# A change to a kernel

A Trainium2 kernel in raw Bass. Each change is traced through the code before it is run; then its result is given, and at the end why.

## The inputs

The reference program's inputs, by name, type and shape:

~~~text
L0_attn_x: float32 [1, 2048, 256]
L0_attn_W_qkv: float32 [256, 768]
L0_attn_W_o: float32 [256, 256]
L0_ffn_w_gate_up: float32 [2048, 256]
L0_ffn_w_proj: float32 [256, 1024]
L1_attn_Wq: float32 [256, 256]
L1_attn_bq: float32 [256]
L1_attn_Wk: float32 [256, 256]
L1_attn_bk: float32 [256]
L1_attn_Wv: float32 [256, 256]
L1_attn_bv: float32 [256]
L1_attn_Wo: float32 [256, 256]
L1_attn_bo: float32 [256]
L1_ffn_w_gate: float32 [256, 1024]
L1_ffn_w_up: float32 [256, 1024]
L1_ffn_w_down: float32 [1024, 256]
~~~

## The kernel

This version passes the check below. Parts that the changes do not touch are left out, as marked.

~~~python
from collections import namedtuple
from contextlib import ExitStack
import numpy as np
import concourse.bass as bass
from concourse import mybir
F32 = mybir.dt.float32
F32R = mybir.dt.float32r
BF16 = mybir.dt.bfloat16
ALU = mybir.AluOpType
ACT = mybir.ActivationFunctionType
AX = mybir.AxisListType
P = 128
TOK = 2048
D = 256
NT = TOK // P
BLK = 512
NB = TOK // BLK
TPB = BLK // P
KD = D // P
HEADS = 16
HD = D // HEADS
HID = 4 * D
# ... lines 23 to 25 left out
HG = 4
NG = HEADS // HG
VW = 32
NPAIR = HEADS // 2
HALF = P // 2
Q_PARTS = (0, 0, 1)
K_PARTS = (0, 1, 0)
SECS = len(Q_PARTS)
XROW = 2 * HD
MROWS = 3
# ... lines 36 to 38 left out
def ds(a, n):
    return bass.ds(a, n)
def named(g, nc, prefix, names):
    sems = [nc.alloc_semaphore(name=f"{prefix}_{n}") for n in names.split()]
# ... lines 43 to 56 left out
def is_first(b):
    return isinstance(b, int) and b == 0
def is_last(b):
    return isinstance(b, int) and b == NB - 1
LN_SEMS = "stat aggr var rstd xn tr xhi xlo"
def dve_stats(e, g, s, b):
    for j in range(TPB):
        ins = e.bn_stats(g.stats[:, j, :], g.x[:, ds(b * TPB + j, 1), :].rearrange("p a d -> p (a d)"))
    ins.then_inc(s.stat, 1)
    e.wait_ge(s.stat, b + 1)
    e.tensor_copy(g.fence[:, 0:1], g.stats[:, 0, 0:1])
    for j in range(TPB):
        ins = e.bn_aggr(g.mv[:, j, :], g.stats[:, j, :])
    ins.then_inc(s.aggr, 1)
    e.wait_ge(s.aggr, b + 1)
    e.tensor_scalar(g.var[:, :], g.mv[:, :, 1], LN_EPS, None, ALU.add).then_inc(s.var, 1)
def dve_normalise(e, g, s, b):
    e.wait_ge(s.rstd, b + 1)
    if not is_first(b):
        e.wait_ge(s.tr, b)
    for j in range(TPB):
        ins = e.tensor_scalar(g.xn[:, j, :], g.x[:, ds(b * TPB + j, 1), :].rearrange("p a d -> p (a d)"),
                              g.mv[:, j, 0:1], g.rstd[:, j:j + 1], ALU.subtract, ALU.mult)
    ins.then_inc(s.xn, 1)
def dve_layernorm(e, g, s, b):
    dve_stats(e, g, s, b)
    dve_normalise(e, g, s, b)
def pool_rstd(e, g, s, b):
    e.wait_ge(s.var, b + 1)
    e.tensor_tensor(g.rstd[:, :], g.var[:, :], g.mhalf[:, :], ALU.pow).then_inc(s.rstd, 1)
def pe_transpose(e, g, s, b, src, bank=0):
    for k in range(KD):
# ... lines 89 to 102 stand in the diff
    with ExitStack() as ctx:
        s = named(g, nc, "set", "cst xin w0 w1 w2 wb ab sums sc big neg mag wh df done misc")
        raw = ctx.enter_context(nc.sbuf_tensor("set_raw", [P, NW], F32))
        wb = ctx.enter_context(nc.sbuf_tensor("set_wb", [P, NW], BF16))
        ab = ctx.enter_context(nc.sbuf_tensor("set_abs", [P, NW], BF16))
        ones = ctx.enter_context(nc.sbuf_tensor("set_ones", [P, P], BF16))
# ... lines 109 to 115 left out
        def _(e):
# ... lines 117 to 127 left out
        def _(e):
# ... lines 129 to 132 left out
            for c in range(n):
                cs = slice(c * C, (c + 1) * C)
                e.wait_ge(s.wh, c + 1)
                e.tensor_tensor(what[:, c % SL, :], what[:, c % SL, :], wb[:, cs], ALU.subtract).then_inc(s.df, 1)
                e.wait_ge(s.df, c + 1)
                e.tensor_tensor(g.wt[:, cs], wb[:, cs], what[:, c % SL, :], ALU.add).then_inc(s.done, 1)
            e.wait_ge(s.done, n)
        @block.scalar
        def _(e):
            for c in range(n):
# ... lines 143 to 145 left out
                e.activation(wb[:, c * C:(c + 1) * C], raw[:, c * C:(c + 1) * C], ACT.Copy).then_inc(s.wb, 1)
# ... lines 147 to 149 left out
        def _(e):
# ... lines 151 to 158 left out
        def _(e):
            e.wait_ge(s.cst, 16)
            e.tensor_copy(g.identb[:, :], g.ident[:, :])
            e.tensor_copy(ones[:, :], g.cst[:, P + BLK:2 * P + BLK]).then_inc(s.cst, 1)
            for c in range(n):
                cs = slice(c * C, (c + 1) * C)
                h = c % SL
                e.wait_ge(s.sums, c + 1)
                e.tensor_scalar(sc[:, cs], g.ps[:, c % 4, :], 1.0 / GROUP, 1e-8, ALU.mult, ALU.max).then_inc(s.sc, 1)
                if c >= SL:
                    e.wait_ge(s.done, c - SL + 1)
                e.tensor_scalar(what[:, h, :], wb[:, cs], 0.0, 2.0, ALU.is_gt, ALU.mult).then_inc(s.neg, 1)
                e.wait_ge(s.sc, c + 1)
                e.scalar_tensor_tensor(out=mag[:, h, :], in0=sc[:, cs], scalar=257.0 / 512.0, in1=ab[:, cs],
                                       op0=ALU.mult, op1=ALU.is_lt).then_inc(s.big, 1)
                e.wait_ge(s.big, c + 1)
                e.tensor_tensor(mag[:, h, :], mag[:, h, :], sc[:, cs], ALU.mult).then_inc(s.mag, 1)
                e.wait_ge(s.mag, c + 1)
                e.wait_ge(s.neg, c + 1)
                e.scalar_tensor_tensor(out=what[:, h, :], in0=what[:, h, :], scalar=-1.0, in1=mag[:, h, :],
                                       op0=ALU.add, op1=ALU.mult).then_inc(s.wh, 1)
# ... lines 180 to 182 left out
def split_phase(nc, g, name, splits, loads=(), small=()):
    with ExitStack() as ctx:
        s = named(g, nc, name, "w hi lo sm")
        C = 1024
        block = ctx.enter_context(nc.Block())
        def pieces():
# ... lines 189 to 193 left out
        def _(e):
            fetch(e, s.w, loads)
            for dst, src in small:
                e.dma_start(dst, src).then_inc(s.sm, 16)
            if small:
                e.wait_ge(s.sm, 16 * len(small))
        @block.scalar
        def _(e):
            for i, c, m in pieces():
                if loads and i == len(splits) - len(loads) and c == 0:
                    e.wait_ge(s.w, 16 * len(loads))
                raw, hi, _ = splits[i]
                e.activation(hi[:, c:c + m], raw[:, c:c + m], ACT.Copy).then_inc(s.hi, 1)
        @block.vector
        def _(e):
            for q, (i, c, m) in enumerate(pieces()):
                raw, hi, lo = splits[i]
                e.wait_ge(s.hi, q + 1)
                e.tensor_tensor(lo[:, c:c + m], raw[:, c:c + m], hi[:, c:c + m].bitcast(F32), ALU.subtract).then_inc(s.lo, 1)
            e.wait_ge(s.lo, q + 1)
def ffn_phase(nc, g, name, ternary, out=None, ahead=()):
# ... lines 215 to 217 left out
    with ExitStack() as ctx:
        s = named(g, nc, name, names)
        def sb(n, shape, dt):
            return ctx.enter_context(nc.sbuf_tensor(f"{name}_{n}", shape, dt))
        g.xh, g.xl = sb("xh", [P, KD, BLK], F32R), sb("xl", [P, KD, BLK], F32R)
# ... lines 223 to 244 left out
        xp, hp = [g.xh, g.xl], [hh, hl]
        block = ctx.enter_context(nc.Block())
        @block.tensor
        def _(e):
            def gate_up(b, c):
# ... lines 250 to 255 left out
                for half in range(2):
                    col = half * HID + c * P
                    for k in range(KD):
                        if c == 0 and half == 0:
                            e.wait_ge(s.xlo, b * KD + k + 1)
                        for q, (w, x) in enumerate(terms):
                            ins = e.matmul(g.ps[:, slots[c] + half, :], w_up[w][:, k, col:col + P], xp[x][:, k, :],
                                           start=k == 0 and q == 0, stop=k == KD - 1 and q == len(terms) - 1)
                ins.then_inc(s.gu, 1)
            def down(b, u, tiles=range(TPB)):
# ... lines 266 to 268 left out
                for j in tiles:
                    todo = [(i, w, x) for i in range(GCH) for w, x in terms]
                    for q, (i, w, x) in enumerate(todo):
                        ins = e.matmul(g.ps[:, 6 + j // 2, (j % 2) * D:(j % 2 + 1) * D], hp[x][:, u, i, j * P:(j + 1) * P],
# ... lines 273 to 276 left out
            def squares(b):
                e.wait_ge(s.sqc, b * NCH + NCH)
                for j in range(TPB):
                    for u in range(2):
                        ins = e.matmul(g.ps[:, 4, j:j + 1], ssq[:, u, j * P:(j + 1) * P], g.one_col[:, :],
                                       start=j == 0 and u == 0, stop=u == 1, skip_group_check=True)
                ins.then_inc(s.sqs, 1)
            def transposes(b):
                e.wait_ge(s.xn, b + 1)
                if not is_first(b):
                    if ternary and not (isinstance(b, int) and b == 1):
                        e.wait_ge(s.ms, b - 1)
                    if not ternary:
                        e.wait_ge(s.mul, b * NCH - 3)
                pe_transpose(e, g, s, b, lambda j, k: g.xn[:, j, k * P:(k + 1) * P], TB)
# ... lines 292 to 317 left out
        def _(e):
# ... lines 319 to 365 left out
        def _(e):
# ... lines 367 to 377 left out
            PAIRS = [(0, 1), (0, 2), (0, 3), (1, 2), (1, 3), (2, 3)]
            def choose(b, u, i):
                un = b * 2 + u
                if i == 0:
                    e.wait_ge(s.abs, b * NCH + u * GCH + GCH)
                if i < 2:
                    for q in range(3 * i, 3 * i + 3):
                        ins = e.tensor_tensor(win[:, q, :], ab[:, u, PAIRS[q][0], :], ab[:, u, PAIRS[q][1], :], ALU.is_ge)
# ... lines 386 to 392 left out
                else:
                    e.wait_ge(s.sum, un + 1)
# ... lines 395 to 397 left out
                    e.tensor_tensor(rank[:, 3, :], rank[:, 3, :], win[:, 5, :], ALU.add).then_inc(s.rank, 1)
                    e.wait_ge(s.rank, un + 1)
                    for m, (bound, op) in enumerate([(1.5, ALU.is_gt), (0.5, ALU.is_gt), (-0.5, ALU.is_gt), (1.5, ALU.is_lt)]):
                        e.scalar_tensor_tensor(out=ab[:, u, m, :], in0=rank[:, m, :], scalar=bound, in1=h32[:, u, m, :],
                                               op0=op, op1=ALU.mult).then_inc(s.keep, 1)
            def mean_squares(b):
                e.wait_ge(s.sqs, b + 1)
                e.tensor_scalar(ms[:, :], g.ps[:, 4, 0:TPB], 4.0 / HID, 4.0 * RMS_EPS, ALU.mult, ALU.add).then_inc(s.ms, 1)
            def residual(b):
# ... lines 407 to 409 left out
                for j in range(TPB):
                    xt = g.x[:, ds(b * TPB + j, 1), :].rearrange("p a d -> p (a d)")
                    ins = e.scalar_tensor_tensor(out=xt, in0=g.ps[:, 6 + j // 2, (j % 2) * D:(j % 2 + 1) * D],
                                                 scalar=inv[:, j:j + 1] if ternary else 0.5, in1=xt, op0=ALU.mult, op1=ALU.add)
                ins.then_inc(s.res, 1)
# ... lines 415 to 452 left out
        def _(e):
            def lo(b, c):
                e.wait_ge(s.hhi, b * NCH + c + 1)
                e.tensor_tensor(hl[:, c // GCH, c % GCH, :], hs[:, c // GCH, c % GCH, :],
                                hh[:, c // GCH, c % GCH, :].bitcast(F32), ALU.subtract).then_inc(s.hlo, 1)
            def sum_squares(b, u):
                for i in range(1, GCH):
                    n = b * NCH + u * GCH + i
                    e.wait_ge(s.sq, n + 1)
                    if i == 1:
                        if u == 0 and not is_first(b):
                            e.wait_ge(s.sqs, b)
                        e.tensor_tensor(ssq[:, u, :], sq[:, 0, :], sq[:, 1, :], ALU.add).then_inc(s.sqc, 2)
                    else:
                        e.wait_ge(s.sqc, n)
                        e.tensor_tensor(ssq[:, u, :], ssq[:, u, :], sq[:, i % 2, :], ALU.add).then_inc(s.sqc, 1)
# ... lines 469 to 492 left out
        if out is not None:
            @block.sync
            def _(e):
                for b in range(NB):
                    e.wait_ge(s.res, b + 1)
                    e.dma_start(out.rearrange("(t p) d -> p t d", p=P)[:, b * TPB:(b + 1) * TPB, :],
                                g.x[:, b * TPB:(b + 1) * TPB, :]).then_inc(s.out, 16)
                e.wait_ge(s.out, 16 * NB)
        else:
            @block.sync
# ... lines 503 to 536 stand in the diff
        def body(b):
            for m in range(NM):
                if rope and not (is_first(b) and m < 2):
                    e.wait_ge(s.za, 2 * (b * NM + m - 1))
                if not rope and not is_first(b):
                    e.wait_ge(s.r1, (b - 1) * NM + m + 1)
                for swapped in range(2 if rope else 1):
                    col = swapped * 3 * D + m * P
                    bank = 2 + 2 * (m % 2) + swapped if rope else 2 + m
                    for k in range(KD):
# ... lines 547 to 573 stand in the diff
            body(b)
    def scalar(e):
        def body(b):
            for m in range(NM):
                if rope:
                    e.wait_ge(s.zc, b * NM + m + 1)
                else:
# ... lines 581 to 640 stand in the diff
        e.memset(g.v[:, :, :, HD:HD + 1], 1.0).then_inc(s.vinit, 1)
        def body(b):
            if not is_last(b):
# ... lines 644 to 687 stand in the diff
    def parts_stored(e):
        for n in range(NM * NB - NS, NM * NB):
            e.wait_ge(cp[slot(n // NM, n % NM)], stored(n // NM, n % NM))
# ... lines 691 to 705 stand in the diff
        s = named(g, nc, name, names)
        def sb(n, shape, dt, c=ctx):
# ... lines 708 to 722 stand in the diff
        SB, OB = 3, 7
        QLOAD = (2 * SECS + 2) * 16
        STEPS = [(qb, hg) for qb in range(NB) for hg in range(NG)]
        NS = len(STEPS)
        first = [0]
        mbase = [0]
        for qb, _ in STEPS:
            first.append(first[-1] + TPB * (qb + 1))
            mbase.append(mbase[-1] + HG // 2 * TPB * (qb + 1))
# ... lines 732 to 737 stand in the diff
        def maxima_place(st):
            return max(0, 2 * (first[st] - LEAD))
        def row_place(st):
            return maxima_place(st) + 2
        def out_place(st):
            return 2 * first[st + 1] + LAG + 1
        def due(p):
            for st in range(NS):
                end = maxima_place(st)
                if p < end:
                    begin = maxima_place(st - 1)
                    return mbase[st] + -(-(mbase[st + 1] - mbase[st]) * (p - begin) // (end - begin))
            return mbase[NS]
        def max_item(k):
            st = max(i for i in range(NS) if mbase[i] <= k)
            qb = STEPS[st][0]
            p, rest = divmod(k - mbase[st], TPB * (qb + 1))
            t, c = divmod(rest, qb + 1)
            return st, qb, p, t, c, BLK if c < qb else (t + 1) * P
        def rows_of(h):
            return slice(h % 2 * HALF, h % 2 * HALF + g.krows)
        def key_tile(st, u):
            qb = STEPS[st][0]
            return (TPB * qb + u, u * P) if u < TPB else (u - TPB, 0)
        def pv_halves(off):
            w = BLK - off
# ... lines 764 to 786 stand in the diff
                if k == mbase[st]:
                    if qb == 0:
                        e.wait_ge(s.qrest if hg else s.ql, QLOAD)
                    else:
# ... lines 791 to 797 stand in the diff
                    for m in range(2 if c == qb else 0):
                        e.matmul(g.ps[:, bank + x, w - P:w], g.tri[half, (2 + m) * P:(3 + m) * P],
                                 g.tri[half, m * P:(m + 1) * P], start=m == 0, stop=False, skip_group_check=True)
                for x in range(2):
                    e.matmul(g.ps[:, bank + x, 0:w], qt[rows_of(x), pair, t * P:(t + 1) * P],
# ... lines 803 to 809 stand in the diff
                hp = STEPS[st][1] * HG // 2 + half
                if u == 0 and half == 0:
                    e.wait_ge(s.cdma, 32 * (st + 1))
                for x in range(2):
                    i = 4 * un + 2 * half + x
# ... lines 815 to 820 stand in the diff
                    e.matmul(g.ps[:, i % SB, off:BLK], g.kt[rows_of(x), hp, kt * P:(kt + 1) * P],
                             qt[rows_of(x), hp, off:BLK], start=u >= TPB, stop=True,
                             skip_group_check=u < TPB).then_inc(s.st, 1)
            def values(un, half):
                st, u = where(un)
                kt, off = key_tile(st, u)
                tiles = first[st + 1] - first[st]
                cols = pv_halves(off)[half]
                if half == 0:
                    e.wait_ge(s.ex, 4 * un + 4)
                    if u == 0 and st:
                        e.wait_ge(s.ose, st)
                if cols is None:
                    return
                lo, hi = cols
                for h in range(HG):
                    ins = e.matmul(g.ps[h * VW:h * VW + HD + 1, OB, lo:hi], g.v[:, kt, STEPS[st][1] * HG + h, :],
                                   pr[:, un % PB, h, lo:hi], start=u == 0 and half == 0, stop=u == tiles - 1,
                                   skip_group_check=True)
                if hi == BLK:
                    ins.then_inc(s.pv, 1)
            def maxima_rows(st):
                e.wait_ge(s.cfin, st + 1)
                psb = g.ps[:, open_slot(), :].bitcast(BF16)
                for t in range(TPB):
                    ins = e.transpose(psb[0:MROWS * HG, t * P:(t + 1) * P], crow[:, t, :], g.identb[:, :])
                ins.then_inc(s.ct, 1)
                close_slot(s.ctc, st + 1)
            def output(st):
                nonlocal read
                e.wait_ge(s.ose, st + 1)
                bank = open_slot()
                for t in range(TPB):
                    ins = e.transpose(g.ps[:, bank, t * P:(t + 1) * P], osb[:, t * P:(t + 1) * P], g.ident[:, :])
# ... lines 855 to 866 stand in the diff
                    if p == row_place(st):
                        maxima_rows(st)
# ... lines 869 to 889 stand in the diff
            def finish_maxima(st):
                qb = STEPS[st][0]
                e.wait_ge(s.mx, read)
                if st:
                    e.wait_ge(s.cfin, st)
# ... lines 895 to 902 stand in the diff
                po = g.ps[:, slot_bank(ring), :].rearrange("p (t h w) -> p t h w", t=TPB, h=HG)
                e.reciprocal(rinv[:, :, :], po[:, :, :, HD]).then_inc(s.ri, 1)
                e.wait_ge(s.ri, st + 1)
                yv = g.y[:, st * TPB:(st + 1) * TPB, :].rearrange("p t (h d) -> p t h d", h=HG)
                e.tensor_tensor(yv, po[:, :, :, 0:HD], rinv[:, :, :].unsqueeze(3).broadcast_to([P, TPB, HG, HD]),
# ... lines 908 to 916 stand in the diff
                for st in range(1, NS):
                    if p == row_place(st):
                        ring += 1
                for st in range(NS - 1):
                    if p == out_place(st):
                        normalise(st)
            normalise(NS - 1)
            e.wait_ge(s.mx, read)
        @block.gpsimd
        def _(e):
            kv.gpsimd(e)
            cr = crow[:, :, :].rearrange("p t (r a h) -> p a h r t", r=2, a=MROWS)
            whole, rest = [t[:, :, :].rearrange("p (h r) t -> p h r t", r=2) for t in (cneg, crem)]
            for st in range(NS):
# ... lines 931 to 933 left out
                e.tensor_copy(cr[:, 0], whole).then_inc(s.cp, 1)
                e.wait_ge(s.cp, 3 * st + 1)
                e.tensor_tensor(rest, whole, cr[:, 0], ALU.subtract).then_inc(s.cp, 1)
                e.wait_ge(s.cp, 3 * st + 2)
                e.tensor_copy(cr[:, 1], rest).then_inc(s.cp, 1)
                e.wait_ge(s.cp, 3 * st + 3)
                e.tensor_tensor(cr[:, 2], rest, cr[:, 1], ALU.subtract).then_inc(s.cfin, 1)
# ... lines 941 to 947 stand in the diff
                    e.wait_ge(s.cdma, 32 * st)
                psb = g.ps[:, bank, :].bitcast(BF16)
                e.activation(ctt[:, :], psb[0:MROWS * HG, 0:BLK], ACT.Copy).then_inc(s.ctc, 1)
            def exps(un, half):
                st, u = where(un)
                off = key_tile(st, u)[1]
                for x in range(2):
                    h = 2 * half + x
                    i = 4 * un + h
# ... lines 957 to 964 stand in the diff
                e.wait_ge(s.pv, first[st + 1])
                if st:
# ... lines 967 to 973 stand in the diff
                ring += due(p + 1) - due(p)
                for st in range(1, NS):
                    if p == row_place(st):
                        rows(st, slot_bank(ring))
                        ring += 1
                for st in range(NS - 1):
                    if p == out_place(st):
                        ring += 1
                    if p == 2 * first[st + 1] + LAG - 1:
                        copy_out(st)
            copy_out(NS - 1)
        @block.sync
        def _(e):
            def load_q(qb, hg, n, loaded):
                pairs, toks = slice(hg // 2, (hg + n) // 2), slice(qb * BLK, (qb + 1) * BLK)
                for sec in range(SECS):
                    src = a["qk_scratch"][Q_PARTS[sec], 0, hg * HD:(hg + n) * HD, toks].rearrange("(h r d) t -> r d h t", r=2, d=HD)
                    for r in range(2):
                        row = r * HALF + sec * HD + (sec == 2) * (g.bias_rows + MROWS)
                        e.dma_start(qt[row:row + HD, pairs, :].bitcast(F32), src[r]).then_inc(loaded, 16)
                for r in range(2):
                    e.dma_start(qt[r * HALF + XROW:r * HALF + mrow + MROWS, pairs, :].bitcast(F32),
                                qx[:, hg:hg + n, toks].rearrange("x (h r) t -> r x h t", r=2)[r]).then_inc(loaded, 16)
            def rows(st):
                hg = STEPS[st][1]
                e.wait_ge(s.ctc, st + 1)
                for r in range(2):
                    e.dma_start(qt[r * HALF + mrow:r * HALF + mrow + MROWS, hg * HG // 2:(hg + 1) * HG // 2, :].bitcast(F32),
                                ctt[r * MROWS * HG // 2:(r + 1) * MROWS * HG // 2, :].bitcast(F32)).then_inc(s.cdma, 16)
            def first_queries(e, rest):
                if rest:
                    load_q(0, HG, HEADS - HG, s.qrest)
                else:
                    kv.queries_stored(e, 0)
# ... lines 1008 to 1017 stand in the diff
                    if st == 1:
                        e.wait_ge(s.qrest, QLOAD)
                    kv.queries_stored(e, qb + 1)
                    load_q(qb + 1, hg * HG, HG, s.ql)
            e.wait_ge(s.cdma, 32 * NS)
def project_phase(nc, g, name, bias, loads=()):
    with ExitStack() as ctx:
        s = named(g, nc, name, "tr xhi xlo o res" + (" w0 w1 whi wlo" if loads else ""))
        def sb(n, shape, dt):
            return ctx.enter_context(nc.sbuf_tensor(f"{name}_{n}", shape, dt))
        yh, yl = sb("yh", [P, 2, KD, BLK], F32R), sb("yl", [P, 2, KD, BLK], F32R)
        wo = [t[:, :].rearrange("p (k n) -> p k n", k=KD) for t in (g.wo_h, g.wo_l)]
        yp = [yh, yl]
        C = 1024
        splits = [(loads[0][2], g.wgu_h, g.wgu_l), (loads[1][2], g.wdn_h, g.wdn_l)] if loads else []
# ... lines 1033 to 1035 left out
        def _(e):
            yv = g.y[:, :, :].rearrange("p (b a t) c -> p b a t c", b=NB, a=NG)
            def transposes(b):
                if b >= 2:
                    e.wait_ge(s.xlo, (b - 1) * KD)
                for a in range(NG):
                    k, r = a // (NG // KD), a % (NG // KD) * HG * HD
                    for j in range(TPB):
                        ins = e.matmul(g.ps[r:r + HG * HD, 2 * (b % 2) + k, j * P:(j + 1) * P], yv[:, b, a, j, :],
                                       g.ident[:, :], start=True, stop=True)
                ins.then_inc(s.tr, 1)
            def project(b):
                e.wait_ge(s.xlo, b * KD + KD)
                for j in range(TPB):
# ... lines 1050 to 1052 left out
                    for q, (k, w, x) in enumerate(todo):
                        ins = e.matmul(g.ps[:, 4 + j, 0:D], yp[x][:, b % 2, k, j * P:(j + 1) * P], wo[w][:, k, :],
                                       start=q == 0, stop=not bias and q == len(todo) - 1)
                    if bias:
                        ins = e.matmul(g.ps[:, 4 + j, 0:D], g.one_row[:, :], g.brow[:, D:2 * D], start=False, stop=True)
                    ins.then_inc(s.o, 1)
# ... lines 1059 to 1064 left out
        def _(e):
            for b in range(NB):
# ... lines 1067 to 1069 left out
                for k in range(KD):
                    e.activation(yh[:, b % 2, k, :], g.ps[:, 2 * (b % 2) + k, :], ACT.Copy).then_inc(s.xhi, 1)
                if loads and b >= 2:
                    e.wait_ge((s.w0, s.w1)[b - 2], 16)
                    for i, cut in cuts:
                        if i == b - 2:
                            raw, hi, _ = splits[i]
                            e.activation(hi[:, cut], raw[:, cut], ACT.Copy).then_inc(s.whi, 1)
        @block.gpsimd
        def _(e):
            for q, (i, cut) in enumerate(cuts):
                raw, hi, lo = splits[i]
                e.wait_ge(s.whi, q + 1)
                e.tensor_tensor(lo[:, cut], raw[:, cut], hi[:, cut].bitcast(F32), ALU.subtract).then_inc(s.wlo, 1)
            if cuts:
                e.wait_ge(s.wlo, len(cuts))
        @block.vector
        def _(e):
            def low_parts(b):
                for k in range(KD):
                    e.wait_ge(s.xhi, b * KD + k + 1)
                    e.tensor_tensor(yl[:, b % 2, k, :], g.ps[:, 2 * (b % 2) + k, :], yh[:, b % 2, k, :].bitcast(F32),
                                    ALU.subtract).then_inc(s.xlo, 1)
            low_parts(0)
            for b in range(NB):
                if b < NB - 1:
                    low_parts(b + 1)
                for j in range(TPB):
                    e.wait_ge(s.o, b * TPB + j + 1)
                    xt = g.x[:, b * TPB + j, :]
                    e.tensor_tensor(xt, g.ps[:, 4 + j, 0:D], xt, ALU.add).then_inc(s.res, 1)
            e.wait_ge(s.res, NB * TPB)
        @block.sync
        def _(e):
# ... lines 1104 to 1108 left out
def build(nc, a, out):
    with ExitStack() as ctx:
        def sb(n, shape, dt, c=ctx):
            return c.enter_context(nc.sbuf_tensor(n, shape, dt))
        g = Shared()
        g.sems = []
        g.ps = ctx.enter_context(nc.psum_tensor("psum", [P, 8, 512], F32))
# ... lines 1116 to 1137 left out
                g.bqk, g.brow = sb("bqk", [P, 8], F32, c), sb("brow", [1, 2 * D], F32, c)
# ... lines 1139 to 1170 left out
def shape_constants():
# ... lines 1172 to 1196 left out
    rope = np.stack([np.tile(np.cos(angle).T, (P // HD, 1)), np.tile((np.sin(angle) * sign).T, (P // HD, 1))])
    return {"consts": consts, "tri": tri.astype(bf), "in_kx": kx, "in_qx_alibi": qx,
            "in_qx_rope": np.zeros((MROWS, HEADS, TOK), f32), "rope": rope.astype(f32)}
def kernel(**inputs):
# ... lines 1201 to 1225 left out
    a["qk_scratch"] = nc.dram_tensor("qk_scratch", (2, 2, D, TOK), F32, kind="Internal").ap()
# ... lines 1227 to 1232 left out
~~~

## The check

Each version is built for the chip and then run in the instruction-level simulator with its race detector on. The run must end, and the outputs must be finite and agree with the reference within bounds. A version can fail by a data race, a semaphore race, a deadlock, NaN or inf, wrong values, a read of memory that it has not written, or a refusal by the build. The simulator fills memory that was never written with NaN and refuses most reads of bytes that still belong to an earlier tile.

## Change 1, to the kernel above

~~~diff
--- before.py
+++ after.py
@@ -89,14 +89,16 @@
         for j in range(TPB):
             ins = e.transpose(g.ps[:, bank + k, j * P:(j + 1) * P], src(j, k), g.ident[:, :])
     ins.then_inc(s.tr, 1)
-def act_hi(e, g, s, b, bank=0):
+def act_hi(e, g, s, b, bank=0, half=None):
     e.wait_ge(s.tr, b + 1)
+    xh = g.xh if half is None else g.xh[:, half]
     for k in range(KD):
-        e.activation(g.xh[:, k, :], g.ps[:, bank + k, :], ACT.Copy).then_inc(s.xhi, 1)
-def dve_lo(e, g, s, b, bank=0):
+        e.activation(xh[:, k, :], g.ps[:, bank + k, :], ACT.Copy).then_inc(s.xhi, 1)
+def dve_lo(e, g, s, b, bank=0, half=None):
+    xh, xl = (g.xh, g.xl) if half is None else (g.xh[:, half], g.xl[:, half])
     for k in range(KD):
         e.wait_ge(s.xhi, b * KD + k + 1)
-        e.tensor_tensor(g.xl[:, k, :], g.ps[:, bank + k, :], g.xh[:, k, :].bitcast(F32), ALU.subtract).then_inc(s.xlo, 1)
+        e.tensor_tensor(xl[:, k, :], g.ps[:, bank + k, :], xh[:, k, :].bitcast(F32), ALU.subtract).then_inc(s.xlo, 1)
 def setup_phase(nc, g, a):
     NW = KD * 2 * HID + NCH * D
     C = 512
@@ -503,34 +505,43 @@
             def _(e):
                 fetch(e, s.next, ahead)
                 e.wait_ge(s.next, 16 * len(ahead))
-Projections = namedtuple("Projections", "tensor scalar vector gpsimd sync queries_stored parts_stored keys_loaded "
-                         "banks_read")
+Projections = namedtuple("Projections", "tensor scalar vector gpsimd sync load_k queries_stored parts_stored keys_loaded "
+                         "pairs_read values_read")
 def projections(nc, g, name, rope, a, sb, splits, small):
-    names = LN_SEMS + " sm whi wlo qk p0 r1 v vev vtab vinit cp0 cp1 cp2 cp3 cp4 cp5 kl" + (" za zc tab" if rope else "")
+    NS = 6
+    names = LN_SEMS + " sm whi wlo qk p0 r1 v vev vtab vinit cp0 cp1 cp2 cp3 cp4 cp5 kl0 kl1 kl2 kl3" + (" za zc tab0 tab1" if rope else "")
     s = named(g, nc, name, names)
     g.xn = sb("xn", [P, TPB, D], F32)
-    g.xh, g.xl = sb("xh", [P, KD, BLK], F32R), sb("xl", [P, KD, BLK], F32R)
+    g.xh, g.xl = sb("xh", [P, 2, KD, BLK], F32R), sb("xl", [P, 2, KD, BLK], F32R)
     n_w = KD * (5 if rope else 3) * D
     wqkv_h, wqkv_l = sb("w_h", [P, n_w], F32R), sb("w_l", [P, n_w], F32R)
     NM = 4
-    NS = 6 if rope else 5
-    parts = sb("parts", [P, NS, 2, BLK], F32R)
     C = 1024
     splits = [(splits[0], wqkv_h, wqkv_l), (splits[1], g.wo_h, g.wo_l)]
     pieces = [(i, c, min(C, raw.shape[1] - c)) for i, (raw, _, _) in enumerate(splits) for c in range(0, raw.shape[1], C)]
+    first_pieces = sum(1 for i, _, _ in pieces if i == 0)
     spare = g.y[:, :, :].rearrange("p a c -> p (a c)").rearrange("p (s n) -> p s n", n=BLK)
-    z, zb, cs = spare[:, 0:NM, :], spare[:, NM:NM + 2, :], spare[:, NM + 2:NM + 4, :]
+    own = sb("parts", [P, NS if rope else NS - 4, 2, BLK], F32R)
+    if rope:
+        z, zb, cs = spare[:, 0:2, :], spare[:, 2:4, :], spare[:, 4:8, :].rearrange("p (b t) n -> p b t n", b=2)
     wq = [t[:, :].rearrange("p (k n) -> p k n", k=KD) for t in (wqkv_h, wqkv_l)]
     xp = [g.xh, g.xl]
     terms = [(0, 0), (0, 1), (1, 0)]
     cp = [s.cp0, s.cp1, s.cp2, s.cp3, s.cp4, s.cp5]
+    kl = [s.kl0, s.kl1, s.kl2, s.kl3]
+    tab = [s.tab0, s.tab1] if rope else []
     def section(sec):
         return sec * HD + (sec == 2) * (g.bias_rows + MROWS)
     def slot(b, m):
         return (b * NM + m) % NS
+    def parts(b, m):
+        q = slot(b, m)
+        if rope:
+            return own[:, q, :, :]
+        return own[:, q, :, :] if q < NS - 4 else spare[:, 2 * (q - NS + 4):2 * (q - NS + 5), :].bitcast(F32R)
     def stored(b, m):
         return 16 * ((b * NM + m) // NS + 1)
-    def tensor(e):
+    def tensor(e, first_products):
         def transposes(b):
             e.wait_ge(s.xn, b + 1)
             pe_transpose(e, g, s, b, lambda j, k: g.xn[:, j, k * P:(k + 1) * P])
@@ -547,27 +558,29 @@
                         if m == 0 and not swapped:
                             e.wait_ge(s.xlo, b * KD + k + 1)
                         for q, (w, x) in enumerate(terms):
-                            ins = e.matmul(g.ps[:, bank, :], wq[w][:, k, col:col + P], xp[x][:, k, :],
+                            ins = e.matmul(g.ps[:, bank, :], wq[w][:, k, col:col + P], xp[x][:, b % 2, k, :],
                                            start=k == 0 and q == 0, stop=k == KD - 1 and q == len(terms) - 1)
                 ins.then_inc(s.qk, 1)
-            if rope and not is_last(b):
-                transposes(b + 1)
+                if is_last(b):
+                    first_products(m)
+                elif m == 2:
+                    transposes(b + 1)
             if not is_first(b):
                 e.wait_ge(s.vev, 2 * b)
             for j in range(TPB):
                 dst = g.ps[:, 6 + j // 2, (j % 2) * D:(j % 2 + 1) * D]
                 todo = [(k, w, x) for k in range(KD) for w, x in terms]
                 for q, (k, w, x) in enumerate(todo):
-                    ins = e.matmul(dst, xp[x][:, k, j * P:(j + 1) * P], wq[w][:, k, 2 * D:3 * D],
+                    ins = e.matmul(dst, xp[x][:, b % 2, k, j * P:(j + 1) * P], wq[w][:, k, 2 * D:3 * D],
                                    start=q == 0, stop=not rope and q == len(todo) - 1)
                 if rope:
                     ins = e.matmul(dst, g.one_row[:, :], g.brow[:, 0:D], start=False, stop=True)
                 if j % 2:
                     ins.then_inc(s.v, 1)
-            if not rope and not is_last(b):
-                transposes(b + 1)
+                if is_last(b):
+                    first_products(NM + j)
         transposes(0)
-        e.wait_ge(s.wlo, len(pieces))
+        e.wait_ge(s.wlo, first_pieces)
         if small:
             e.wait_ge(s.sm, 16 * len(small))
         for b in range(NB):
@@ -581,60 +594,73 @@
                     e.wait_ge(s.qk, b * NM + m + 1)
                 if b * NM + m >= NS:
                     e.wait_ge(cp[slot(b, m)], stored(b, m) - 16)
-                e.activation(parts[:, slot(b, m), 0, :], z[:, m, :] if rope else g.ps[:, 2 + m, :], ACT.Copy).then_inc(s.p0, 1)
+                e.activation(parts(b, m)[:, 0, :], z[:, m % 2, :] if rope else g.ps[:, 2 + m, :], ACT.Copy).then_inc(s.p0, 1)
+                if m == 2 and not is_last(b):
+                    act_hi(e, g, s, b + 1, half=(b + 1) % 2)
             for v in range(2):
                 e.wait_ge(s.v, b * 2 + v + 1)
                 e.activation(g.v[:, b * TPB + 2 * v:b * TPB + 2 * v + 2, :, 0:HD],
                              g.ps[:, 6 + v, :].rearrange("p (j h d) -> p j h d", j=2, d=HD), ACT.Copy).then_inc(s.vev, 1)
-            if not is_last(b):
-                act_hi(e, g, s, b + 1)
         for i, c, m in pieces:
             raw, hi, _ = splits[i]
             e.activation(hi[:, c:c + m], raw[:, c:c + m], ACT.Copy).then_inc(s.whi, 1)
-        act_hi(e, g, s, 0)
+        act_hi(e, g, s, 0, half=0)
+        e.wait_ge(s.wlo, len(pieces))
         for b in range(NB):
             body(b)
-    def vector(e):
+    def vector(e, first_maxima):
         def rotate(b, m):
             n = b * NM + m
             slot = 2 + 2 * (m % 2)
             if m == 0:
-                e.wait_ge(s.tab, 32 * b + 32)
+                e.wait_ge(tab[b % 2], 32 * (b // 2) + 32)
             e.wait_ge(s.qk, n + 1)
-            e.scalar_tensor_tensor(out=z[:, m, :], in0=g.ps[:, slot, :], scalar=g.bqk[:, m:m + 1], in1=cs[:, 0, :],
+            if not (is_first(b) and m < 2):
+                e.wait_ge(s.r1, n - 1)
+            e.scalar_tensor_tensor(out=z[:, m % 2, :], in0=g.ps[:, slot, :], scalar=g.bqk[:, m:m + 1], in1=cs[:, b % 2, 0, :],
                                    op0=ALU.add, op1=ALU.mult).then_inc(s.za, 1)
             if not (is_first(b) and m < 2):
                 e.wait_ge(s.zc, n - 1)
             e.scalar_tensor_tensor(out=zb[:, m % 2, :], in0=g.ps[:, slot + 1, :], scalar=g.bqk[:, NM + m:NM + m + 1],
-                                   in1=cs[:, 1, :], op0=ALU.add, op1=ALU.mult).then_inc(s.za, 1)
+                                   in1=cs[:, b % 2, 1, :], op0=ALU.add, op1=ALU.mult).then_inc(s.za, 1)
         def remainder(b, m):
             e.wait_ge(s.p0, b * NM + m + 1)
-            e.tensor_tensor(parts[:, slot(b, m), 1, :], z[:, m, :] if rope else g.ps[:, 2 + m, :],
-                            parts[:, slot(b, m), 0, :].bitcast(F32), ALU.subtract).then_inc(s.r1, 1)
+            e.tensor_tensor(parts(b, m)[:, 1, :], z[:, m % 2, :] if rope else g.ps[:, 2 + m, :],
+                            parts(b, m)[:, 0, :].bitcast(F32), ALU.subtract).then_inc(s.r1, 1)
         def body(b):
-            if not is_last(b):
-                dve_stats(e, g, s, b + 1)
             for m in range(NM):
                 if rope:
                     rotate(b, m)
+                    if m == NM - 1 and not is_last(b):
+                        dve_lo(e, g, s, b + 1, half=(b + 1) % 2)
                     if m:
                         remainder(b, m - 1)
                 else:
                     remainder(b, m)
-                if not is_last(b) and m == 1:
+                    if m == 2 and not is_last(b):
+                        dve_lo(e, g, s, b + 1, half=(b + 1) % 2)
+                if not is_last(b) and m == 0:
                     dve_normalise(e, g, s, b + 1)
+                if is_last(b):
+                    first_maxima(m)
             if rope:
                 remainder(b, NM - 1)
-            if not is_last(b):
-                dve_lo(e, g, s, b + 1)
+            if b + 2 < NB:
+                dve_stats(e, g, s, b + 2)
+            if is_last(b):
+                for j in range(TPB):
+                    first_maxima(NM + j)
         dve_layernorm(e, g, s, 0)
         for q, (i, c, m) in enumerate(pieces):
             raw, hi, lo = splits[i]
             e.wait_ge(s.whi, q + 1)
             e.tensor_tensor(lo[:, c:c + m], raw[:, c:c + m], hi[:, c:c + m].bitcast(F32), ALU.subtract).then_inc(s.wlo, 1)
-        dve_lo(e, g, s, 0)
+        dve_lo(e, g, s, 0, half=0)
+        dve_stats(e, g, s, 1)
         if small:
             e.wait_ge(s.sm, 16 * len(small))
+        if rope:
+            e.wait_ge(s.wlo, len(pieces))
         for b in range(NB):
             body(b)
     def gpsimd(e):
@@ -644,44 +670,45 @@
                 pool_rstd(e, g, s, b + 1)
             for m in range(NM if rope else 0):
                 e.wait_ge(s.za, 2 * (b * NM + m + 1))
-                e.tensor_tensor(z[:, m, :], z[:, m, :], zb[:, m % 2, :], ALU.add).then_inc(s.zc, 1)
+                e.tensor_tensor(z[:, m % 2, :], z[:, m % 2, :], zb[:, m % 2, :], ALU.add).then_inc(s.zc, 1)
         pool_rstd(e, g, s, 0)
         for b in range(NB):
             body(b)
+    def load_k(e, b):
+        for c in range(NM // 2, NM):
+            e.wait_ge(cp[slot(b, c)], stored(b, c))
+        for sec in range(SECS):
+            src = a["qk_scratch"][K_PARTS[sec], 1, :, ds(b * BLK, BLK)].rearrange("(h r d) t -> r d h t", r=2, d=HD)
+            for r in range(2):
+                row = r * HALF + section(sec)
+                e.dma_start(g.kt[row:row + HD, :, ds(b * BLK, BLK)].bitcast(F32), src[r]).then_inc(kl[b], 16)
     def sync(e, first_queries):
         def tables(b):
             for t in range(2):
-                e.dma_start(cs[:, t, :], a["rope"][t, :, ds(b * BLK, BLK)]).then_inc(s.tab, 16)
-        def load_k(b):
-            for c in range(NM // 2, NM):
-                e.wait_ge(cp[slot(b, c)], stored(b, c))
-            for sec in range(SECS):
-                src = a["qk_scratch"][K_PARTS[sec], 1, :, ds(b * BLK, BLK)].rearrange("(h r d) t -> r d h t", r=2, d=HD)
-                for r in range(2):
-                    row = r * HALF + section(sec)
-                    e.dma_start(g.kt[row:row + HD, :, ds(b * BLK, BLK)].bitcast(F32), src[r]).then_inc(s.kl, 16)
+                e.dma_start(cs[:, b % 2, t, :], a["rope"][t, :, ds(b * BLK, BLK)]).then_inc(tab[b % 2], 16)
         for dst, src in small:
             e.dma_start(dst, src).then_inc(s.sm, 16)
         if rope:
+            e.wait_ge(s.wlo, len(pieces))
             tables(0)
         for r in range(2):
             e.dma_start(g.kt[r * HALF + XROW:r * HALF + XROW + g.bias_rows + MROWS, :, :].bitcast(F32),
                         a["kx"][8 - g.bias_rows:].rearrange("x (h r) t -> r x h t", r=2)[r]).then_inc(s.vtab, 16)
         for b in range(NB):
+            if rope and b < NB - 1:
+                if b:
+                    e.wait_ge(s.za, 2 * NM * b)
+                tables(b + 1)
             for m in range(NM):
-                if rope and m == NM - 1 and b < NB - 1:
-                    e.wait_ge(s.za, 2 * NM * (b + 1))
-                    tables(b + 1)
                 e.wait_ge(s.r1, b * NM + m + 1)
                 dst = a["qk_scratch"][:, m // 2, m % 2 * P:(m % 2 + 1) * P, b * BLK:(b + 1) * BLK]
-                e.dma_start(dst.rearrange("a p t -> p a t"), parts[:, slot(b, m), :, :].bitcast(F32)).then_inc(cp[slot(b, m)], 16)
-                if m == 0 and b:
-                    load_k(b - 1)
-                if m == 1 and b == NB - 2:
+                e.dma_start(dst.rearrange("a p t -> p a t"), parts(b, m).bitcast(F32)).then_inc(cp[slot(b, m)], 16)
+                if b == 1 and m == 0:
+                    load_k(e, 0)
+                if b == 1 and m == 3:
                     first_queries(e, 0)
-                if m == 1 and b == NB - 1:
+                if b == 2 and m == 1:
                     first_queries(e, 1)
-        load_k(NB - 1)
     def queries_stored(e, b):
         for m in range(NM // 2):
             e.wait_ge(cp[slot(b, m)], stored(b, m))
@@ -691,15 +718,17 @@
     def keys_loaded(e, b):
         if b == 0:
             e.wait_ge(s.vtab, 32)
-        e.wait_ge(s.kl, 16 * 2 * SECS * (b + 1))
-    def banks_read(e):
+        e.wait_ge(kl[b], 16 * 2 * SECS)
+    def pairs_read(e):
         if rope:
             e.wait_ge(s.za, 2 * NM * NB)
         else:
             e.wait_ge(s.r1, NM * NB)
+    def values_read(e):
         e.wait_ge(s.vev, 2 * NB)
         e.wait_ge(s.vinit, 1)
-    return Projections(tensor, scalar, vector, gpsimd, sync, queries_stored, parts_stored, keys_loaded, banks_read)
+    return Projections(tensor, scalar, vector, gpsimd, sync, load_k, queries_stored, parts_stored, keys_loaded,
+                       pairs_read, values_read)
 def attention_phase(nc, g, name, rope, a, qx, splits, small):
     names = "ql qrest amm mx cfin cm cp ct ctc cdma st ex pv ose ot ri"
     with ExitStack() as ctx:
@@ -708,15 +737,15 @@
             return c.enter_context(nc.sbuf_tensor(f"{name}_{n}", shape, dt))
         qt = sb("qt", [P, NPAIR, BLK], F32R)
         g.v = sb("v", [P, NT, HEADS, HD + 1], F32)
-        with ExitStack() as before:
-            kv = projections(nc, g, f"{name}_kv", rope, a, lambda n, shape, dt: sb(f"kv_{n}", shape, dt, before), splits, small)
-        mrow = XROW + g.bias_rows
-        PB = 3
         mp = sb("maxima", [P, 2, HG, TPB, NB], F32)
         cneg = sb("cneg", [P, HG, TPB], F32)
         crem = sb("crem", [P, HG, TPB], F32)
         crow = sb("crow", [P, TPB, MROWS * HG], BF16)
         ctt = sb("ct", [MROWS * HG, BLK], F32R)
+        with ExitStack() as before:
+            kv = projections(nc, g, f"{name}_kv", rope, a, lambda n, shape, dt: sb(f"kv_{n}", shape, dt, before), splits, small)
+        mrow = XROW + g.bias_rows
+        PB = 3
         osb = sb("o", [P, BLK], F32)
         rinv = sb("rinv", [P, TPB, HG], F32)
         pr = sb("probs", [P, PB, HG, BLK], F32)
@@ -732,6 +761,8 @@
         UNITS = first[-1]
         LAG, LEAD = 3, 4
         PLACES = 2 * UNITS + LAG
+        AHEAD = (0, 0, 1, 1, 1, 1, 2, 2)
+        EARLY = mbase[1] + 2
         def where(unit):
             st = max(i for i in range(NS) if first[i] <= unit)
             return st, unit - first[st]
@@ -764,23 +795,27 @@
             return [(off, off + w // 2), (off + w // 2, BLK)] if w > 2 * P else [(off, BLK), None]
         def slot_bank(r):
             return SB + 2 * (r % 2)
+        def ahead(i):
+            return range(sum(AHEAD[:i]), sum(AHEAD[:i + 1]))
         block = ctx.enter_context(nc.Block())
         @block.tensor
         def _(e):
-            kv.tensor(e)
-            kv.banks_read(e)
             free = [None, None]
             ring = 0
             read = 0
             def open_slot():
                 if free[ring % 2] is not None:
                     e.wait_ge(*free[ring % 2])
+                elif ring:
+                    kv.values_read(e)
+                else:
+                    kv.pairs_read(e)
                 return slot_bank(ring)
             def close_slot(sem, value):
                 nonlocal ring
                 free[ring % 2] = (sem, value)
                 ring += 1
-            def max_products(k):
+            def max_products(k, bank=None):
                 nonlocal read
                 st, qb, p, t, c, w = max_item(k)
                 hg = STEPS[st][1]
@@ -791,7 +826,11 @@
                         e.wait_ge(s.ql, QLOAD * (NG * (qb - 1) + hg + 2))
                     if hg == 0:
                         kv.keys_loaded(e, qb)
-                bank = open_slot()
+                own = bank is None
+                if own:
+                    bank = open_slot()
+                elif k:
+                    e.wait_ge(s.mx, k)
                 pair = hg * HG // 2 + p
                 for x in range(2):
                     half = slice(x * HALF, (x + 1) * HALF)
@@ -803,7 +842,11 @@
                              g.kt[rows_of(x), pair, c * BLK:c * BLK + w], start=c < qb, stop=True,
                              skip_group_check=c == qb).then_inc(s.amm, 1)
                 read += 1
-                close_slot(s.mx, read)
+                if own:
+                    close_slot(s.mx, read)
+            def first_products(i):
+                for k in ahead(i):
+                    max_products(k, 0)
             def scores(un, half):
                 st, u = where(un)
                 kt, off = key_tile(st, u)
@@ -815,6 +858,8 @@
                     rows = slice(x * HALF, (x + 1) * HALF)
                     if i >= SB:
                         e.wait_ge(s.ex, i - SB + 1)
+                    elif i < 2:
+                        e.wait_ge(s.mx, mbase[1])
                     for c in range(2 if u < TPB else 0):
                         e.matmul(g.ps[:, i % SB, off:off + P], g.tri[rows, c * P:(c + 1) * P],
                                  g.tri[rows, (2 + c) * P:(3 + c) * P], start=c == 0, stop=False, skip_group_check=True)
@@ -855,12 +900,13 @@
                 ins.then_inc(s.ot, 1)
                 read += 1
                 close_slot(s.mx, read)
-            for k in range(due(0)):
+            kv.tensor(e, first_products)
+            for k in range(mbase[1], EARLY):
                 max_products(k)
             maxima_rows(0)
+            for k in range(EARLY, due(0)):
+                max_products(k)
             for p in range(PLACES):
-                if p < 2 * UNITS:
-                    scores(p // 2, p % 2)
                 for k in range(due(p), due(p + 1)):
                     max_products(k)
                 for st in range(1, NS):
@@ -869,21 +915,23 @@
                 for st in range(NS - 1):
                     if p == out_place(st):
                         output(st)
+                if p < 2 * UNITS:
+                    scores(p // 2, p % 2)
                 if p >= LAG:
                     values((p - LAG) // 2, (p - LAG) % 2)
             output(NS - 1)
         @block.vector
         def _(e):
-            kv.vector(e)
             ring = 0
             read = 0
-            def maxima(k):
+            def maxima(k, bank=None):
                 nonlocal ring, read
                 st, qb, p, t, c, w = max_item(k)
-                bank = slot_bank(ring)
+                if bank is None:
+                    bank = slot_bank(ring)
+                    ring += 1
                 e.wait_ge(s.amm, 2 * k + 2)
                 e.tensor_reduce(mp[:, st % 2, 2 * p:2 * p + 2, t, c], g.ps[:, bank:bank + 2, 0:w], AX.X, ALU.max).then_inc(s.mx, 1)
-                ring += 1
                 read += 1
                 if k + 1 == mbase[st + 1]:
                     finish_maxima(st)
@@ -895,8 +943,13 @@
                 e.tensor_reduce(cneg[:, :, :].rearrange("p h t -> p (h t)"),
                                 mp[:, st % 2, :, :, 0:qb + 1].rearrange("p h t c -> p (h t) c"), AX.X, ALU.max,
                                 negate=True).then_inc(s.cm, 1)
+            def first_maxima(i):
+                for k in ahead(i):
+                    maxima(k, 0)
             def normalise(st):
                 nonlocal ring, read
+                if st == 0:
+                    kv.parts_stored(e)
                 e.wait_ge(s.ot, st + 1)
                 if st == NS - 1:
                     e.wait_ge(s.mx, read)
@@ -908,9 +961,12 @@
                                 ALU.mult).then_inc(s.mx, 1)
                 ring += 1
                 read += 1
-            for k in range(due(0)):
+            kv.vector(e, first_maxima)
+            for k in range(mbase[1], EARLY):
                 maxima(k)
             ring += 1
+            for k in range(EARLY, due(0)):
+                maxima(k)
             for p in range(PLACES):
                 for k in range(due(p), due(p + 1)):
                     maxima(k)
@@ -941,7 +997,7 @@
         @block.scalar
         def _(e):
             kv.scalar(e)
-            ring = due(0)
+            ring = EARLY - mbase[1]
             def rows(st, bank):
                 e.wait_ge(s.ct, st + 1)
                 if st:
@@ -957,8 +1013,6 @@
                     e.wait_ge(s.st, i + 1)
                     if h == 0 and un >= PB:
                         e.wait_ge(s.pv, un - PB + 1)
-                    if h == 0 and un == 1:
-                        kv.parts_stored(e)
                     e.activation(pr[:, un % PB, h, off:BLK], g.ps[:, i % SB, off:BLK], ACT.Exp,
                                  scale=HD ** -0.5).then_inc(s.ex, 1)
             def copy_out(st):
@@ -967,7 +1021,7 @@
                     e.wait_ge(s.ot, st)
                 e.activation(osb[:, :], g.ps[:, OB, :], ACT.Copy).then_inc(s.ose, 1)
             rows(0, slot_bank(ring))
-            ring += 1
+            ring = due(0) - mbase[1] + 1
             for p in range(PLACES):
                 if p < 2 * UNITS:
                     exps(p // 2, p % 2)
@@ -1008,10 +1062,13 @@
                     load_q(0, 0, HG, s.ql)
             kv.sync(e, first_queries)
             rows(0)
+            kv.load_k(e, 1)
             for st in range(NS):
                 qb, hg = STEPS[st]
                 if st < NS - 1:
                     rows(st + 1)
+                if st < NB - 2:
+                    kv.load_k(e, st + 2)
                 if qb < NB - 1:
                     e.wait_ge(s.st, 4 * first[st + 1])
                     e.wait_ge(s.ql, QLOAD * (st + 1))
~~~

### Trace

1. Hunks in order.
- `act_hi`/`dve_lo` gain `half`.
- `xh`/`xl` get two halves.
- `kl` splits into kl0-3 and `tab` into tab0/1. `parts` becomes a function over `own` and `spare`, and `z` shrinks to two slots.
- PE: `transposes(b + 1)` moves after m=2, and `first_products` is called in the last block.
- ACT: `act_hi` moves to m=2. ACT waits for all of `wlo` before its bodies.
- DVE: r1 wait in `rotate`, stats one block earlier, `dve_lo` at m=3 or m=2, and `first_maxima`.
- Pool indexes z by m%2.
- SP: `load_k` exported, table prefetch, earlier first queries.
- `banks_read` splits into `pairs_read`/`values_read`. `mp`..`ctt` move ahead of `before`.
- `AHEAD`/`EARLY`, ring starts, banks 0/1 for the first eight products, scores later in each place, and `parts_stored` moved to `normalise(0)`.

2. Layernorm pipeline. `dve_stats(1)` follows `dve_layernorm(0)`. Does it overwrite `g.var` while Pool reads it? `dve_normalise(0)` waited rstd≥1, so Pool's read is over. Pool's `pool_rstd(1)` waits var≥2, issued behind `normalise(0)` in DVE's strict FIFO, with stat and aggr waits between. For b=1, `dve_stats(3)` comes at the end, after `normalise(2)` waited rstd≥3. The last, `b + 2 < NB`, stops at block 3. Four stats, four normalises.

3. Transposes into banks 0/1 after m=2 of block b. The earlier readers are `act_hi(b)` and `dve_lo(b)`; m=0 waited `xlo` b*KD+k+1 for both k, and each xlo follows its xhi. xn≥b+2 comes from DVE after m=0, which of PE's products in block b needs only qk m=0. ACT writes half (b+1)%2 after tr≥b+2; that half's last readers were block b-1's value matmuls, older on PE, whose matmuls complete in program order. `dve_lo` waits xhi, hence the same point.

4. Can the rope order stall? DVE: rotate0, normalise, rotate1, rem0, rotate2, rem1, rotate3, dve_lo, rem2, rem3. rotate3 has n=4b+3 and waits r1≥4b+2: rem1 gives it. rotate0 of the next block waits 4b+3 (rem2), rotate1 waits 4b+4 (rem3). `dve_lo` needs ACT beyond p0(2), which needs zc for m=2, which needs rotate2. PE reaches its transposes with za≥2(4b+1), so no cycle. z slot reuse: r1 implies p0, which implies zc. zb keeps the zc≥n-1 wait.

5. Tables. tables(0) follows wlo; tables(1) uses the other half at b=0; tables(2) waits za≥8, all of block 0; tables(3) waits za≥16. tab0 is expected at 32 then 64, and tables(2) is issued only after DVE passed 32, so two transfers never fill one count early.

6. Spare space. `yv` covers 64 rows of 64 columns, 4096 floats, eight 512-slots. Rope: 2+2+4=8. Other phase: q=2..5 gives 0:2, 2:4, 4:6, 6:8. If raw weights lie in y, who protects them? ACT, and in the rope phase DVE and SP too, wait wlo = len(pieces) before writing; in the other phase DVE's writes follow ACT's p0. PE's shorter wait, `first_pieces`, covers only `wq`, which piece i=0 fills.

7. Stores and reloads. Item n uses slot n%6. load_k(0): items 2,3, value 16. load_k(1): items 6,7, slots 0,1, value 32; item 12's part was written only after cp0≥32, so a later store cannot stand in. load_k(2): 10,11 at 32. load_k(3): 14,15, slots 2,3, at 48. Each brings 6*16=96 on its own kl, as `keys_loaded` expects. first_queries(0) at b=1, m=3 waits items 0,1 at 16, already proven by items 6,7.

8. First products. mbase[1]=2*4*1=8, and AHEAD sums to 8 over NM+TPB=8 calls. Item 0 falls at m=2 of block 3 in banks 0,1; their readers ended by xlo in m=0. Item k waits mx≥k. ql=128 and kl0=96 come from SP at b=1. DVE takes item 0 at m=2, item 1 at m=3, which PE's next item needs; rem2 and rem3 wait for ACT's p0, which waits for old stores and for Pool's zc (rope) or PE's qk. No mutual wait. Scores i=0,1 wait mx≥8 before banks 0,1; i=2 uses bank 2, covered by `pairs_read`.

9. Ring. maxima_place(1)=0 and (2)=8, so due(0)=mbase[2]=16. PE: items 8,9, rows at ring 2, items 10..15, ring 9. DVE: 2, +1, +6 = 9. ACT: EARLY-8=2, then 16-8+1=9. All agree. Ring 0, banks 3/4, waits `pairs_read`; ring 1, banks 5/6, waits `values_read`, which also precedes bank 7. A bank collision there would raise a hardware error by the Trainium skill's PSUM page, but both entries are guarded.

10. Scores moved behind `maxima_rows` and `output`. Does PE wait on what ACT does after exps(p)? `output(st)` at 2*first+4 waits `ose`, made at ACT place 2*first+2. The ctc-guarded slot is reopened at p+1 earliest, since only an output can follow the rows within p. cfin comes from maxima due two places earlier. No cycle. load_k(1) behind rows(0) is needed only at st=4 (products from place 16), and rows(0), rows(1) do not need it.

11. `parts_stored` left ACT; does `pr` overlie `own`? If the stack places in order: xn 4096, xh 8192, xl 8192, w_h 10240 or 6144, w_l the same, so `own` starts at 40960 or 32768. osb 2048 + rinv 64 + pr 24576 ends at 26688, below both. It overlies PE operands, and ACT waits for `st`, later on PE. y is first written in `normalise(0)`, after parts_stored covers items 10..15, all six slots.

12. The moved `mp`, `cneg`, `crow`, `ctt` now lie outside `before`, so writing `mp` in block 3 touches no live projection buffer. Rope growth is 8192 + about 2.8 KiB; the remaining allocations are left out, so a total cannot be formed. New operands are F32R views or the same op forms; Pool touches SBUF only. Partial indexing `g.xh[:, half]` resembles `cr[:, 0]`.

13. Weighing: no printed line yields a race, cycle or stale read. The riskiest new access is the first products in banks 0/1 during the last projection block, closed by the `xlo` waits, `e.wait_ge(s.mx, k)` and `e.wait_ge(s.mx, mbase[1])`. Residual risk is the unseen SBUF total in the rope phase. The forecast is a pass.

Verdict before the run: it passes the check (chance of passing: 80 in 100).

### Result

The version passed the check.

## Why change 1 passed

A near version failed with a semaphore race:

~~~text
SemaphoreRace: DVE (I-17776) waits for semaphore $169 l1_att_kv_tab >= 32, which can be met by SP (I-20491) (incremented it to 16), SP (I-20492) (incremented it to 32) and also by SP (I-20495) (incremented it to 48), SP (I-20496) (incremented it to 64): on hardware the wait may pass after either.
~~~

From that version to this one (the hunks that bear on the fault; one other is left out):

~~~diff
--- before.py
+++ after.py
@@ -510,5 +510,5 @@
 def projections(nc, g, name, rope, a, sb, splits, small):
     NS = 6
-    names = LN_SEMS + " sm whi wlo qk p0 r1 v vev vtab vinit cp0 cp1 cp2 cp3 cp4 cp5 kl" + (" za zc tab" if rope else "")
+    names = LN_SEMS + " sm whi wlo qk p0 r1 v vev vtab vinit cp0 cp1 cp2 cp3 cp4 cp5 kl0 kl1 kl2 kl3" + (" za zc tab0 tab1" if rope else "")
     s = named(g, nc, name, names)
     g.xn = sb("xn", [P, TPB, D], F32)
@@ -529,4 +529,6 @@
     terms = [(0, 0), (0, 1), (1, 0)]
     cp = [s.cp0, s.cp1, s.cp2, s.cp3, s.cp4, s.cp5]
+    kl = [s.kl0, s.kl1, s.kl2, s.kl3]
+    tab = [s.tab0, s.tab1] if rope else []
     def section(sec):
         return sec * HD + (sec == 2) * (g.bias_rows + MROWS)
@@ -612,6 +614,8 @@
             slot = 2 + 2 * (m % 2)
             if m == 0:
-                e.wait_ge(s.tab, 32 * b + 32)
+                e.wait_ge(tab[b % 2], 32 * (b // 2) + 32)
             e.wait_ge(s.qk, n + 1)
+            if not (is_first(b) and m < 2):
+                e.wait_ge(s.r1, n - 1)
             e.scalar_tensor_tensor(out=z[:, m % 2, :], in0=g.ps[:, slot, :], scalar=g.bqk[:, m:m + 1], in1=cs[:, b % 2, 0, :],
                                    op0=ALU.add, op1=ALU.mult).then_inc(s.za, 1)
@@ -678,9 +682,9 @@
             for r in range(2):
                 row = r * HALF + section(sec)
-                e.dma_start(g.kt[row:row + HD, :, ds(b * BLK, BLK)].bitcast(F32), src[r]).then_inc(s.kl, 16)
+                e.dma_start(g.kt[row:row + HD, :, ds(b * BLK, BLK)].bitcast(F32), src[r]).then_inc(kl[b], 16)
     def sync(e, first_queries):
         def tables(b):
             for t in range(2):
-                e.dma_start(cs[:, b % 2, t, :], a["rope"][t, :, ds(b * BLK, BLK)]).then_inc(s.tab, 16)
+                e.dma_start(cs[:, b % 2, t, :], a["rope"][t, :, ds(b * BLK, BLK)]).then_inc(tab[b % 2], 16)
         for dst, src in small:
             e.dma_start(dst, src).then_inc(s.sm, 16)
@@ -695,5 +699,4 @@
                 if b:
                     e.wait_ge(s.za, 2 * NM * b)
-                    e.wait_ge(s.tab, 32 * (b + 1))
                 tables(b + 1)
             for m in range(NM):
@@ -716,5 +719,5 @@
         if b == 0:
             e.wait_ge(s.vtab, 32)
-        e.wait_ge(s.kl, 16 * 2 * SECS * (b + 1))
+        e.wait_ge(kl[b], 16 * 2 * SECS)
     def pairs_read(e):
         if rope:
~~~

The easiest place to break is the table prefetch. SP issues `tables(0)` and, at b=0, `tables(1)` with no wait between them, so four DMAs can be in flight.

In the near version all four incremented one `tab`. DVE's first wait, `e.wait_ge(s.tab, 32 * b + 32)`, asks for 32. The message says I-20491 and I-20492 can meet it, and so can I-20495 and I-20496; only `tables` increments `tab`, so the increments to 16 and 32 are `tables(0)` and those to 48 and 64 are `tables(1)`. The removed wait `32 * (b + 1)` stood under `if b:`, so it came too late for the first pair.

The rule comes from the message. The Trainium skill's DMA page gives the chip's side: two in-flight DMAs sharing a semaphore can fill a count before the first has landed.

Here `tab[b % 2]` separates blocks 0 and 1. Block 2 reuses tab0 only after `e.wait_ge(s.za, 2 * NM * b)` with value 8, which implies that DVE passed tab0 ≥ 32. Block 3 reuses tab1 after za ≥ 16. The original kernel prefetched only after za ≥ 8(b+1), so one `tab` sufficed.

`kl` looks similar: `load_k(1)`, `load_k(2)` and `load_k(3)` can overlap before PE's block-1 wait. `kl[b]` with 96 each keeps the blocks' counts apart.

The trace in hindsight. The forecast was right. Step 5 decided it: separate semaphores for the overlapping tables, and reuse only after DVE passed 32. Step 7 found 96 on each block's own kl.

Step 10's "maxima due two places earlier" holds: `row_place(st)` is `maxima_place(st) + 2`, and for st=2 `due(8)` is already `mbase[3]` = 24, so its last product, item 23, is issued at place 7, before place 8, while `row_place(2)` is 10. Step 12's "about 2.8 KiB" is 512+64+64+96+2048 = 2784 bytes, or 2.72 KiB.

Step 11 rested on a guessed allocation order, step 6 on an "if" about raw weights in `y`, and step 12 left the space total open. The pass settles that the build finds space and that the simulator's detector sees no race; it does not confirm the guessed layout.

To carry over. When a change prefetches a DMA one block earlier, check whether two blocks' transfers can now be in flight on one semaphore before the first block's wait, and whether each later reuse of that semaphore is ordered after the wait has passed or after the increments that the wait counts.
